# A change to a kernel

A Trainium2 kernel in raw Bass. Each change is traced through the code before it is run; then its result is given, and at the end why.

## The inputs

The reference program's inputs, by name, type and shape:

~~~text
x: float32 [2048, 128]
adj: int32 [2048, 2048]
L0_gnn_W: float32 [128, 128]
L0_gnn_b_W: float32 [128]
L0_gnn_a_vec: float32 [256]
L0_gnn_b_a: float32 [1]
L0_ffn_Wr: float32 [128, 64]
L0_ffn_br: float32 [64]
L0_ffn_W1: float32 [64, 128, 256]
L0_ffn_b1: float32 [64, 256]
L0_ffn_W2: float32 [64, 256, 128]
L0_ffn_b2: float32 [64, 128]
~~~

## The kernel

This version passes the check below. Parts that the changes do not touch are left out, as marked.

~~~python
# ... lines 1 to 25 stand in the diff
    SLOPE = 0.2
    PENALTY = -(2.0 ** 53)
# ... lines 28 to 30 left out
    with ctx:
        def sb(name, shape, dt=F32):
            return ctx.enter_context(nc.sbuf_tensor(name, shape, dt))
        def sem(name):
# ... lines 35 to 52 stand in the diff
        ones = sb("ones", [P, P], BF16)
        iota_e = sb("iota_e", [P, E])
        iota_i = sb("iota_i", [P, E], I32)
        pidx_i = sb("pidx_i", [P, 1], I32)
# ... lines 57 to 74 stand in the diff
        ve = sb("ve", [P, T])
        rstd = sb("rstd", [P, T])
        st2 = sb("st2", [P, T, 6])
        mv2 = sb("mv2", [P, T, 2])
        ve2 = sb("ve2", [P, T])
        rstd2 = sb("rstd2", [P, T])
# ... lines 81 to 86 left out
        lg = sb("lg", [P, GRP, E])
        top8 = sb("top8", [P, GRP, 8])
        idx8 = sb("idx8", [P, GRP, 8], U32)
        idxf = sb("idxf", [P, GRP, TOPK])
        hot = sb("hot", [P, TOPK, GRP, E])
        both = sb("both", [P, T, E], BF16)
        cnt = sb("cnt", [P, NG + 1, E], BF16)
        cnt_t = sb("cnt_t", [P, 2, E], BF16)
# ... lines 95 to 118 stand in the diff
        t_last = sb("t_last", [P, 1])
# ... lines 120 to 147 stand in the diff
        d_put = sem("d_put")
        s_const = sem("s_const")
        s_pool = sem("s_pool")
        s_fill = sem("s_fill")
# ... lines 152 to 158 left out
        s_was = sem("s_was")
# ... lines 160 to 163 left out
        s_pen = sem("s_pen")
        s_z = sem("s_z")
# ... lines 166 to 170 left out
        s_lk = sem("s_lk")
        s_pt = sem("s_pt")
        s_ea = sem("s_ea")
        s_o = sem("s_o")
# ... lines 175 to 179 left out
        s_rstd2 = sem("s_rstd2")
        s_row = sem("s_row")
        s_x2t = sem("s_x2t")
        s_x2s = sem("s_x2s")
# ... lines 184 to 186 left out
        s_gd = sem("s_gd")
        s_ge = sem("s_ge")
        s_gate = sem("s_gate")
        s_hot = sem("s_hot")
        s_both = sem("s_both")
        s_cnt = sem("s_cnt")
        s_rk = sem("s_rk")
        s_pos = sem("s_pos")
        s_comb = sem("s_comb")
        s_pl = sem("s_pl")
        s_ct = sem("s_ct")
        s_cts = sem("s_cts")
        s_b2 = sem("s_b2")
        s_base = sem("s_base")
# ... lines 201 to 207 stand in the diff
        e_xts = sem("e_xts")
        e_h = sem("e_h")
        e_ha = sem("e_ha")
        e_hb = sem("e_hb")
        e_y = sem("e_y")
        e_ys = sem("e_ys")
        e_id = sem("e_id")
        d_z = [sem(f"d_z{i}") for i in range(4)]
# ... lines 216 to 222 stand in the diff
        def hp(u, b):
            return bank[2 + 2 * b + u % 2][:, 0:P]
        def yp(u):
            return bank[6 + u % 2][:, 0:D]
        def low(t):
            return adj_r[:, t % 4, :].bitcast(F32)
# ... lines 229 to 263 stand in the diff
            for c in range(4):
                for k in range(TOPK):
                    sp.dma_start(zl[:, k, 4 * c:4 * c + 4, :], zt[:, k, 4 * c:4 * c + 4, :]).then_inc(d_z[c], 16)
            ot = out.rearrange("(t p) d -> p t d", p=P)
            for c in range(4):
                sp.wait_ge(s_f2, c + 1)
                sp.dma_start(ot[:, 4 * c:4 * c + 4, :], xs[:, 4 * c:4 * c + 4, :]).then_inc(d_out, 16)
            sp.wait_ge(d_out, 64)
        @block.gpsimd
        def _(pool):
            def link(ins, n=[0]):
                n[0] += 1
                ins.then_inc(s_pl, 1)
                pool.wait_ge(s_pl, n[0])
            pool.memset(expo[:, :], -0.5)
# ... lines 279 to 285 stand in the diff
            link(pool.memset(ones[:, :], 1.0))
            pool.affine_select(out=before[:, :], in_=ones[:, :], compare_op=ALU.is_gt, fill=0.0,
                               base=0, pattern=[[1, P]], channel_multiplier=-1).then_inc(s_pool, 1)
            pool.affine_select(out=upto[:, :], in_=ones[:, :], compare_op=ALU.is_ge, fill=0.0,
                               base=0, pattern=[[1, P]], channel_multiplier=-1).then_inc(s_pool, 1)
# ... lines 291 to 295 left out
            pool.memset(cnt[:, 0, :], 0.0).then_inc(s_pool, 1)
            pool.wait_ge(s_stat, 1)
            pool.tensor_tensor(rstd[:, :], ve[:, :], expo[:, :], ALU.pow).then_inc(s_rstd, 1)
            def rstd_of(t):
                pool.wait_ge(s_mv2, t + 1)
# ... lines 301 to 338 stand in the diff
                pool.wait_ge(e_ys, u + 1)
                pool.wait_ge(e_id, u + 1)
                pool.indirect_dma_start(result[:, :], bass.IndirectOffsetOnAxis(store_row[:, u:u + 1], 0),
                                        ys[:, u, :], None, bounds_check=limit, oob_is_err=False).then_inc(e_put[u], 16)
            tile = pool.alloc_register("tiles_stored")
            pool.reg_mov(tile, U + 1)
            with pool.Fori(1, TILES // U) as i:
                for u in range(U):
                    pool.wait_ge(e_ys, tile)
                    pool.wait_ge(e_id, tile)
                    pool.reg_add(tile, tile, 1)
                    pool.indirect_dma_start(result[:, :], bass.IndirectOffsetOnAxis(store_row[:, u:u + 1], 0),
# ... lines 351 to 365 stand in the diff
            for b in range(4):
                act.wait_ge(s_tr, b + 1)
                act.activation(trow[:, 512 * b:512 * b + 512], bank[b][:, :], ACT.Copy).then_inc(s_trs, 1)
            def scores(t):
                if t == 0:
                    act.wait_ge(s_s8, 1)
                act.wait_ge(s_z, t + 1)
                act.activation(r8[:, t:t + 1], tmax[:, t:t + 1], ACT.Relu, bias=s8[:, t:t + 1], scale=1.0 - SLOPE).then_inc(s_rv, 1)
                act.activation(v2[:, t:t + 1], tmax[:, t:t + 1], ACT.Copy, scale=-SLOPE).then_inc(s_rv, 1)
                act.wait_ge(s_rv, 2 * (t + 1))
                act.activation(c_lo[:, t:t + 1], r8[:, t:t + 1], ACT.Identity, bias=v2[:, t:t + 1], scale=-1.0).then_inc(s_lo, 1)
                act.wait_ge(s_lo, t + 1)
                act.activation(low(t), z_r[:, t % 3, :], ACT.Identity, bias=c_lo[:, t:t + 1], scale=SLOPE).then_inc(s_low, 1)
                act.activation(c_hi[:, t:t + 1], c_lo[:, t:t + 1], ACT.Identity, bias=s8[:, t:t + 1]).then_inc(s_hi, 1)
            def evac(t):
                for b in range(4):
                    act.wait_ge(s_pt, 4 * t + b + 1)
                    if t >= 2:
# ... lines 384 to 425 stand in the diff
            def link(ins):
# ... lines 427 to 433 stand in the diff
            for t in range(T):
                if t % 4 == 0:
                    dve.wait_ge(d_x[t // 4], 16)
# ... lines 437 to 440 left out
            link(ins)
            dve.tensor_scalar(ve[:, :], mv[:, :, 1], EPS, None, ALU.add).then_inc(s_stat, 1)
# ... lines 443 to 451 stand in the diff
                    ins.then_inc(s_norm, 1)
            def h_evac(c):
                dve.wait_ge(s_h, c + 1)
                dve.tensor_tensor(h[:, 2 * c:2 * c + 2, 0:D + 1],
                                  bank[(c + 4) % 8][:, 0:2 * (D + 1)].rearrange("p (t d) -> p t d", t=2),
                                  hbias[:, :].rearrange("p (t d) -> p t d", t=1).to_broadcast([P, 2, D + 1]),
# ... lines 458 to 476 stand in the diff
                dve.wait_ge(s_hi, t + 1)
                z = z_r[:, t % 3, :]
                dve.scalar_tensor_tensor(z, z, c_hi[:, t:t + 1], low(t), ALU.add, ALU.max).then_inc(s_lk, 1)
            def residual(t):
                dve.wait_ge(s_o, t + 1)
                dve.reciprocal(rinv[:, t:t + 1], OB[t % 2][:, D + 1:D + 2]).then_inc(s_ri, 1)
                dve.wait_ge(s_ri, t + 1)
                dve.scalar_tensor_tensor(xs[:, t, :], OB[t % 2][:, 0:D], rinv[:, t:t + 1], xs[:, t, :],
                                         ALU.mult, ALU.add).then_inc(s_x1, 1)
                dve.wait_ge(s_x1, t + 1)
# ... lines 487 to 561 stand in the diff
            dve.tensor_copy(crow[:, :], M1[:, E:2 * E])
            link(dve.tensor_scalar(ci2[:, :], ci[:, :], P.bit_length() - 1, None, ALU.arith_shift_right))
            link(dve.tensor_copy(ntf[:, :], ci2[:, :]))
            dve.tensor_copy(ntrep[:, :], ntf[:, :].to_broadcast([E, P])).then_inc(s_tt, 1)
# ... lines 566 to 577 left out
            dve.tensor_scalar(t_ec[:, :], t_e[:, :], float(E - 1), None, ALU.min)
            link(dve.tensor_tensor(t_start[:, :], t_k[:, :], t_last[:, :], ALU.min))
            dve.tensor_copy(t_vals[:, 0:1], t_ec[:, :])
# ... lines 581 to 611 stand in the diff
                dve.tensor_tensor(xc, xc, zl[:, 1, 4 * c:4 * c + 4, :], ALU.add).then_inc(s_f2, 1)
        @block.tensor
        def _(pe):
# ... lines 615 to 617 left out
            pe.matmul(bank[6][:, 0:1], bwrep[:, :], a_sum[:, :], start=True, stop=True).then_inc(s_wa, 1)
# ... lines 619 to 624 left out
            pe.wait_ge(s_was, 1)
            for b in range(4):
                pe.wait_ge(s_xTs, b + 1)
                pe.matmul(bank[b][:, :], a2w[:, :], xhT[:, 512 * b:512 * b + 512], start=True, stop=True).then_inc(s_tr, 1)
# ... lines 629 to 636 left out
            def turn(t):
                pe.wait_ge(s_lk, t + 1)
                for b in range(4):
# ... lines 640 to 646 left out
                    ins.then_inc(s_pt, 1)
            def attend(t):
                if t >= 2:
                    pe.wait_ge(s_x1, t - 1)
                for j in range(T):
                    b = j // CB
                    if j % CB == 0:
                        pe.wait_ge(s_ea, 4 * t + b + 1)
# ... lines 655 to 717 stand in the diff
            ins.then_inc(s_tp, 1)
            def take(u, w, read=None):
                pe.wait_ge(e_r[u], w)
# ... lines 721 to 734 stand in the diff
                pe.wait_ge(e_hb, n)
                if read is not None:
                    pe.wait_ge(e_ys, read)
                for b in range(HB):
                    ins = pe.matmul(yp(u), hT[:, u, b, :], e[b], start=(b == 0), stop=(b == HB - 1))
                ins.then_inc(e_y, 1)
            def w2_of(e):
# ... lines 742 to 765 stand in the diff
    from concourse.bass_utils import run_bass_kernel_spmd
# ... lines 767 to 783 stand in the diff
    arrays = {k: np.ascontiguousarray(v) for k, v in arrays.items()}
# ... lines 785 to 790 left out
~~~

## The check

Each version is built for the chip and then run in the instruction-level simulator with its race detector on. The run must end, and the outputs must be finite and agree with the reference within bounds. A version can fail by a data race, a semaphore race, a deadlock, NaN or inf, wrong values, a read of memory that it has not written, or a refusal by the build. The simulator fills memory that was never written with NaN and refuses most reads of bytes that still belong to an earlier tile.

## Change 1, to the kernel above

~~~diff
--- before.py
+++ after.py
@@ -1,25 +1,28 @@
 from contextlib import ExitStack
 import concourse.bass as bass
 from concourse import mybir
-def build(nc, x, adj, w, w_t, b_w, a_vec, b_a, wr, br, w1b, w2, b2, out):
+def build(nc, x, adj, weights, biases, w1b, w2, b2, out):
     F32, BF16, I32, U32 = mybir.dt.float32, mybir.dt.bfloat16, mybir.dt.int32, mybir.dt.uint32
     ALU, ACT = mybir.AluOpType, mybir.ActivationFunctionType
     AX = mybir.AxisListType
     P = 128
     N, D = x.shape
     T = N // P
-    E = wr.shape[1]
+    E = b2.shape[0]
     HID = w2.shape[2] * P
     HB = HID // P
     TOPK = 2
     GRP = 4
-    NG = T // GRP
+    START = [0, 4, 8, 12, 14, T]
+    NG = len(START) - 1
+    SIZE = [START[q + 1] - START[q] for q in range(NG)]
     CB = 4
     W1W = HID + HB
     ROW = D + 2
     ID_COL, GATE_COL = D, D + 1
     MAX_TILES = TOPK * N // P + E - 1
-    U = 4
+    U = 6
+    UW = 3
     TILES = -(-MAX_TILES // U) * U
     assert TILES <= P
     EPS = 1e-5
@@ -35,18 +38,43 @@
             return ctx.enter_context(nc.semaphore(name))
         table = nc.dram_tensor("table", (E * N, ROW), F32, kind="Internal").ap()
         result = nc.dram_tensor("result", (TOPK * N, D), F32, kind="Internal").ap()
-        adj_r = sb("adj_r", [P, 4, N], I32)
-        z_r = sb("z_r", [P, 3, N])
-        pen = sb("pen", [P, N], BF16)
-        pt_r = sb("pt_r", [P, 2, T, P])
-        trow = sb("trow", [P, N])
-        h = sb("h", [P, T, D + 2])
+        arena = sb("arena", [P, 12 * N + 2 * T])
+        def carver(at):
+            def carve(width, *dims):
+                view = arena[:, at[0]:at[0] + width]
+                at[0] += width
+                return view
+            return carve
+        carve = carver([0])
+        adj_r = carve(4 * N).bitcast(I32).rearrange("p (s n) -> p s n", s=4)
+        z_r = carve(3 * N).rearrange("p (s n) -> p s n", s=3)
+        pt_r = carve(2 * T * P).rearrange("p (s t i) -> p s t i", s=2, t=T)
+        trow = carve(N)
+        h = carve(T * (D + 2)).rearrange("p (t d) -> p t d", t=T)
+        pen = carve(N).bitcast(BF16).rearrange("p (s n) -> p s n", s=2)
+        carve = carver([0])
+        w1a = carve(E * W1W).rearrange("p (e w) -> p e w", e=E)
+        rows_in = carve(U * ROW).rearrange("p (u w) -> p u w", u=U)
+        xgT = carve(U * P).rearrange("p (u i) -> p u i", u=U)
+        hT = carve(U * HB * P).rearrange("p (u b i) -> p u b i", u=U, b=HB)
+        ys = carve(U * D).rearrange("p (u d) -> p u d", u=U)
+        w1s = carve(UW * W1W).rearrange("p (u w) -> p u w", u=UW)
+        t_rep = carve(3 * P).rearrange("p (k i) -> p k i", k=3)
+        etab = carve(2 * P).bitcast(I32).rearrange("p (k i) -> p k i", k=2)
+        skip = carve(P)
+        crow, strow, tg, t_hot = (carve(E) for _ in range(4))
+        t_junk = carve(2 * E).rearrange("p (k e) -> p k e", k=2)
+        combT = carve(T * P)[0:E, :]
+        zl = arena[:, 0:2 * N].rearrange("p (k t d) -> p k t d", k=TOPK, t=T)
+        xh, xhT = z_r[:, 0, :].rearrange("p (t d) -> p t d", t=T), z_r[:, 1, :]
         s8 = sb("s8", [P, T])
+        fill = sb("fill", [P, ROW])
         xs = sb("xs", [P, T, D])
         w2s = sb("w2s", [P, E, HB, D])
         store_row = sb("store_row", [P, U], I32)
-        rows_out = sb("rows_out", [P, NG, GRP, TOPK, ROW])
+        rows_out = sb("rows_out", [P, T, TOPK, ROW])
         x2T = sb("x2T", [P, GRP * P])
+        a2rep, bwrep, a2w = (x2T[:, k * P:(k + 1) * P] for k in range(3))
         ident = sb("ident", [P, P])
         before = sb("before", [P, P], BF16)
         upto = sb("upto", [P, P], BF16)
@@ -57,18 +85,12 @@
         pidx = sb("pidx", [P, 1])
         ids = sb("ids", [P, T, TOPK], I32)
         expo = sb("expo", [P, T])
-        w_s = sb("w_s", [P, D])
-        wt_s = sb("wt_s", [P, D + 1])
-        a_s = sb("a_s", [P, 2])
+        wts = sb("wts", [P, 2 * D + E + 4])
+        w_s, wt_s, wr_s = wts[:, 0:D], wts[:, D:2 * D + 1], wts[:, 2 * D + 1:2 * D + 1 + E]
+        a_s, bw_c = wts[:, 2 * D + 1 + E:2 * D + 3 + E], wts[:, 2 * D + 3 + E:2 * D + 4 + E]
         a_sum = sb("a_sum", [P, 1])
-        a2rep = sb("a2rep", [P, P])
-        bwrep = sb("bwrep", [P, P])
-        a2w = sb("a2w", [P, P])
-        bw_c = sb("bw_c", [P, 1])
-        hbias = sb("hbias", [P, D + 1])
-        ba_s = sb("ba_s", [P, 1])
-        wr_s = sb("wr_s", [P, E])
-        br_s = sb("br_s", [P, E])
+        bss = sb("bss", [P, D + 1 + E])
+        hbias, br_s = bss[:, 0:D + 1], bss[:, D + 1:D + 1 + E]
         b2_s = sb("b2_s", [E, D])
         st = sb("st", [P, T, 6])
         mv = sb("mv", [P, T, 2])
@@ -95,24 +117,19 @@
         rk = sb("rk", [P, TOPK, GRP, E])
         rank = sb("rank", [P, TOPK, GRP])
         posf = sb("posf", [P, TOPK, GRP])
-        pos = sb("pos", [P, NG, TOPK, GRP], I32)
+        pos = sb("pos", [P, T, TOPK], I32)
         gd = sb("gd", [P, GRP])
         ge = sb("ge", [P, GRP])
         gs = sb("gs", [P, GRP])
         gate = sb("gate", [P, TOPK, GRP])
-        cm = sb("cm", [P, TOPK, GRP, E])
+        cm = rk
+        nm2 = sb("nm2", [P, T])
         comb = sb("comb", [P, T, E])
-        crow = sb("crow", [P, E])
         ci = sb("ci", [E, 1], I32)
         ci2 = sb("ci2", [E, 1], I32)
         ntf = sb("ntf", [E, 1])
         ntrep = sb("ntrep", [E, P], BF16)
-        erow = sb("erow", [P, E])
-        strow = sb("strow", [P, E])
-        tg = sb("tg", [P, E])
         t_e = sb("t_e", [P, 1])
-        t_hot = sb("t_hot", [P, E])
-        t_junk = sb("t_junk", [P, 2, E])
         t_c = sb("t_c", [P, 1])
         t_s = sb("t_s", [P, 1])
         t_k = sb("t_k", [P, 1])
@@ -120,28 +137,10 @@
         t_start = sb("t_start", [P, 1])
         t_ec = sb("t_ec", [P, 1])
         t_vals = sb("t_vals", [P, 3])
-        z_flat = z_r[:, :, :].rearrange("p s n -> p (s n)")
-        ends = [0]
-        def carve(width):
-            ends.append(ends[-1] + U * width)
-            return z_flat[:, ends[-2]:ends[-1]].rearrange("p (u w) -> p u w", u=U)
-        w1s = carve(W1W)
-        rows_in = carve(ROW)
-        xgT = carve(P)
-        hT = carve(HB * P).rearrange("p u (b i) -> p u b i", b=HB)
-        ys = carve(D)
-        rest = z_flat[:, ends[-1]:ends[-1] + 6 * P].rearrange("p (k i) -> p k i", k=6)
-        t_rep, etab, skip = rest[:, 0:3, :], rest[:, 3:5, :].bitcast(I32), rest[:, 5, :]
-        xh = z_r[:, 0, :].rearrange("p (t d) -> p t d", t=T)
-        xhT = z_r[:, 1, :]
-        fill = z_r[:, 2, 0:ROW]
-        combT = adj_r[0:E, 2, :].bitcast(F32)
-        zl = adj_r[:, 0:2, :].bitcast(F32).rearrange("p k (t d) -> p k t d", t=T)
         bank = [ctx.enter_context(nc.psum_tensor(f"bank{i}", [P, 512], F32)) for i in range(8)]
         OB, M0, M1 = bank[4:6], bank[6], bank[7]
         d_x = [sem(f"d_x{i}") for i in range(4)]
         d_small = sem("d_small")
-        d_br = sem("d_br")
         d_w2 = sem("d_w2")
         d_adj = [sem(f"d_adj{i}") for i in range(4)]
         d_fill = sem("d_fill")
@@ -201,7 +200,6 @@
         s_tp = sem("s_tp")
         s_tt = sem("s_tt")
         s_tab = sem("s_tab")
-        e_w = [sem(f"e_w{i}") for i in range(U)]
         e_r = [sem(f"e_r{i}") for i in range(U)]
         e_put = [sem(f"e_put{i}") for i in range(U)]
         e_xt = sem("e_xt")
@@ -216,7 +214,10 @@
         s_f1 = sem("s_f1")
         s_f2 = sem("s_f2")
         d_out = sem("d_out")
-        SMALL = 9 * 16
+        d_w1 = sem("d_w1")
+        s_nm2 = sem("s_nm2")
+        s_eng = sem("s_eng")
+        e_wc = sem("e_wc")
         block = ctx.enter_context(nc.Block())
         def xp(u):
             return bank[u % 2][:, 0:P]
@@ -229,35 +230,45 @@
         @block.sync
         def _(sp):
             xt = x.rearrange("(t p) d -> p t d", p=P)
-            sp.dma_start(xs[:, 0:4, :], xt[:, 0:4, :]).then_inc(d_x[0], 16)
-            sp.dma_start(adj_r[:, 0, :], adj[0:P, :]).then_inc(d_adj[0], 16)
-            for c in range(1, 4):
+            for c in range(4):
                 sp.dma_start(xs[:, 4 * c:4 * c + 4, :], xt[:, 4 * c:4 * c + 4, :]).then_inc(d_x[c], 16)
-            for t in range(1, T):
+            FILLS = 8
+            padded = table.rearrange("(e n) w -> n e w", e=E)[0:P, :, :]
+            for t in range(T):
                 if t >= 4:
                     sp.wait_ge(s_lk, t - 3)
                 sp.dma_start(adj_r[:, t % 4, :], adj[t * P:(t + 1) * P, :]).then_inc(d_adj[t % 4], 16)
-                if t == 4:
-                    sp.wait_ge(s_fill, 3)
-                    sp.dma_start(table.rearrange("(e n) w -> n e w", e=E)[0:P, :, :],
-                                 fill.rearrange("p (e w) -> p e w", e=1).to_broadcast([P, E, ROW])
-                                 ).then_inc(d_fill, 16)
-            sp.dma_start(w2s[:, :, :, :], w2).then_inc(d_w2, 16)
+                if 4 <= t < 4 + FILLS:
+                    e0, ne = (t - 4) * (E // FILLS), E // FILLS
+                    if t == 4:
+                        sp.wait_ge(s_fill, 3)
+                    sp.dma_start(padded[:, e0:e0 + ne, :],
+                                 fill[:, :].rearrange("p (e w) -> p e w", e=1).to_broadcast([P, ne, ROW])).then_inc(d_fill, 16)
+                if t >= 12:
+                    e0, ne = (t - 12) * (E // 4), E // 4
+                    sp.dma_start(w2s[:, e0:e0 + ne, :, :], w2[:, e0:e0 + ne, :, :]).then_inc(d_w2, 16)
+            CH = 8
+            for c in range(E // CH):
+                last = (c + 1) * CH * W1W
+                if last <= 4 * N:
+                    sp.wait_ge(s_lk, T)
+                elif last <= 7 * N:
+                    sp.wait_ge(s_pt, 4 * T)
+                else:
+                    sp.wait_ge(s_o, T)
+                sp.dma_start(w1a[:, c * CH:(c + 1) * CH, :], w1b[:, c * CH:(c + 1) * CH, :]).then_inc(d_w1, 16)
             sp.wait_ge(s_tab, 3)
             for u in range(U):
                 if u == 0:
                     sp.wait_ge(d_put, 16 * TOPK * T)
-                e = sp.value_load(etab[0:1, 0, u:u + 1], min_val=0, max_val=E - 1)
                 r = sp.value_load(etab[0:1, 1, u:u + 1], min_val=0, max_val=E * N - P)
                 sp.dma_start(rows_in[:, u, :], table[bass.ds(r, P), :]).then_inc(e_r[u], 16)
-                sp.dma_start(w1s[:, u, :], w1b[bass.ds(e, 1), :, :].rearrange("e p w -> p (e w)")).then_inc(e_w[u], 16)
             with sp.Fori(1, TILES // U) as i:
                 for u in range(U):
-                    e = sp.value_load(etab[0:1, 0, bass.ds(i * U + u, 1)], min_val=0, max_val=E - 1)
                     r = sp.value_load(etab[0:1, 1, bass.ds(i * U + u, 1)], min_val=0, max_val=E * N - P)
-                    sp.wait_ge(e_put[u], i * 16)
+                    sp.wait_ge(e_ys, i * U + (u + 1 - U))
+                    sp.wait_ge(e_id, i * U + (u + 1 - U))
                     sp.dma_start(rows_in[:, u, :], table[bass.ds(r, P), :]).then_inc(e_r[u], 16)
-                    sp.dma_start(w1s[:, u, :], w1b[bass.ds(e, 1), :, :].rearrange("e p w -> p (e w)")).then_inc(e_w[u], 16)
             for u in range(U):
                 sp.wait_ge(e_put[u], 16 * (TILES // U))
             zt = result.rearrange("(k t p) d -> p k t d", k=TOPK, p=P)
@@ -279,7 +290,7 @@
             link(pool.memset(ident[:, :], 0.0))
             pool.affine_select(out=ident[:, :], in_=ident[:, :], compare_op=ALU.not_equal, fill=1.0,
                                base=0, pattern=[[-1, P]], channel_multiplier=1).then_inc(s_const, 1)
-            pool.memset(fill, 0.0).then_inc(s_fill, 1)
+            pool.memset(fill[:, :], 0.0).then_inc(s_fill, 1)
             pool.wait_ge(s_fill, 1)
             pool.memset(fill[:, ID_COL:ID_COL + 1].bitcast(I32), SKIP).then_inc(s_fill, 2)
             pool.memset(h[:, :, D + 1:D + 2], 1.0).then_inc(s_pool, 1)
@@ -301,38 +312,46 @@
                 pool.tensor_scalar(ve2[:, t:t + 1], mv2[:, t, 1:2], EPS, None, ALU.add).then_inc(s_ve2, 1)
                 pool.wait_ge(s_ve2, t + 1)
                 pool.tensor_tensor(rstd2[:, t:t + 1], ve2[:, t:t + 1], expo[:, 0:1], ALU.pow).then_inc(s_rstd2, 1)
+                pool.wait_ge(s_rstd2, t + 1)
+                pool.tensor_scalar(nm2[:, t:t + 1], mv2[:, t, 0:1], rstd2[:, t:t + 1], -1.0, ALU.mult, ALU.mult).then_inc(s_nm2, 1)
             def counts(q):
                 pool.wait_ge(s_both, q + 1)
-                b = both[:, q * GRP:(q + 1) * GRP, :]
-                link(pool.tensor_tensor(cnt_t[:, :, :], b[:, 0:2, :], b[:, 2:4, :], ALU.add))
-                link(pool.tensor_tensor(cnt_t[:, 0, :], cnt_t[:, 0, :], cnt_t[:, 1, :], ALU.add))
+                b = both[:, START[q]:START[q + 1], :]
+                n = SIZE[q] // 2
+                last = pool.tensor_tensor(cnt_t[:, 0:n, :], b[:, 0:n, :], b[:, n:2 * n, :], ALU.add)
+                if n == 2:
+                    link(last)
+                    last = pool.tensor_tensor(cnt_t[:, 0, :], cnt_t[:, 0, :], cnt_t[:, 1, :], ALU.add)
+                link(last)
                 pool.tensor_tensor(cnt[:, q + 1, :], cnt[:, q, :], cnt_t[:, 0, :], ALU.add).then_inc(s_cnt, 1)
-            def place(t):
-                q, g = t // GRP, t % GRP
+            def place(q, t):
                 pool.wait_ge(s_pos, q + 1)
                 for k in range(TOPK):
-                    pool.indirect_dma_start(table[:, :], bass.IndirectOffsetOnAxis(pos[:, q, k, g:g + 1], 0),
-                                            rows_out[:, q, g, k, :], None).then_inc(d_put, 16)
+                    pool.indirect_dma_start(table[:, :], bass.IndirectOffsetOnAxis(pos[:, t, k:k + 1], 0),
+                                            rows_out[:, t, k, :], None).then_inc(d_put, 16)
             def combine(q):
-                pool.wait_ge(s_gate, q + 1)
+                n = SIZE[q]
                 for k in range(TOPK):
-                    ins = pool.tensor_tensor(cm[:, k, :, :], hot[:, k, :, :],
-                                             gate[:, k, :].rearrange("p (g e) -> p g e", e=1).to_broadcast([P, GRP, E]), ALU.mult)
+                    ins = pool.tensor_tensor(cm[:, k, 0:n, :], hot[:, k, 0:n, :],
+                                             gate[:, k, 0:n].rearrange("p (g e) -> p g e", e=1).to_broadcast([P, n, E]), ALU.mult)
                 link(ins)
-                pool.tensor_tensor(comb[:, GRP * q:GRP * q + GRP, :], cm[:, 0, :, :], cm[:, 1, :, :], ALU.add).then_inc(s_comb, 1)
+                pool.tensor_tensor(comb[:, START[q]:START[q + 1], :], cm[:, 0, 0:n, :], cm[:, 1, 0:n, :], ALU.add).then_inc(s_comb, 1)
             for s in range(3, T + 12):
                 if 0 <= s - 3 < T:
                     rstd_of(s - 3)
-                if s == 12:
-                    pool.wait_ge(d_fill, 16)
+                if s == START[1] + 9:
+                    pool.wait_ge(d_fill, 16 * 8)
                 for q in range(NG):
-                    if s == GRP * q + 10:
+                    z = START[q + 1]
+                    if s == z + 7:
                         counts(q)
-                    if s == GRP * q + 12:
-                        place(GRP * q)
-                        combine(q)
-                    if GRP * q + 12 < s < GRP * q + 12 + GRP:
-                        place(s - 12)
+                    if s == z + 9:
+                        place(q, START[q])
+                        if q < NG - 1:
+                            combine(q)
+                    if z + 9 < s < z + 9 + SIZE[q]:
+                        place(q, START[q] + s - (z + 9))
+            combine(NG - 1)
             limit = pool.alloc_register("last_result_row")
             pool.reg_mov(limit, TOPK * N - 1)
             for u in range(U):
@@ -351,15 +370,9 @@
                                             ys[:, u, :], None, bounds_check=limit, oob_is_err=False).then_inc(e_put[u], 16)
         @block.scalar
         def _(act):
-            for dst, src in ((w_s[:, :], w), (wt_s[:, 0:D], w_t),
-                             (a_s[:, :], a_vec),
-                             (bw_c[:, :], b_w.rearrange("(p o) -> p o", o=1)),
-                             (hbias[:, 0:D], b_w.rearrange("(o d) -> o d", o=1).to_broadcast([P, D])),
-                             (ba_s[:, :], b_a.rearrange("(o d) -> o d", o=1).to_broadcast([P, 1])),
-                             (wr_s[:, :], wr),
-                             (br_s[:, :], br.rearrange("(o d) -> o d", o=1).to_broadcast([P, E])),
-                             (b2_s[:, :], b2)):
-                act.dma_start(dst, src).then_inc(d_small, 16)
+            act.dma_start(wts[:, :], weights).then_inc(d_small, 16)
+            act.dma_start(bss[:, :], biases.to_broadcast([P, D + 1 + E])).then_inc(d_small, 16)
+            act.dma_start(b2_s[:, :], b2).then_inc(d_small, 16)
             for b in range(4):
                 act.wait_ge(s_xT, b + 1)
                 act.activation(xhT[:, 512 * b:512 * b + 512], bank[b][:, :], ACT.Copy).then_inc(s_xTs, 1)
@@ -384,42 +397,54 @@
                         act.wait_ge(s_o, t - 1)
                     act.activation(pt_r[:, t % 2, CB * b:CB * b + CB, :].rearrange("p c i -> p (c i)"),
                                    bank[b][:, :], ACT.Exp).then_inc(s_ea, 1)
+            def norm(t):
+                act.wait_ge(s_nm2, t + 1)
+                act.activation(rows_out[:, t, :, 0:D],
+                               xs[:, t, :].rearrange("p (k d) -> p k d", k=1).to_broadcast([P, TOPK, D]),
+                               ACT.Identity, bias=nm2[:, t:t + 1], scale=rstd2[:, t:t + 1]).then_inc(s_row, 1)
             def route_a(q):
                 act.wait_ge(s_x2t, q + 1)
-                act.activation(x2T[:, :], M0[:, :], ACT.Copy).then_inc(s_x2s, 1)
+                n = SIZE[q] * P
+                act.activation(x2T[:, 0:n], M0[:, 0:n], ACT.Copy).then_inc(s_x2s, 1)
             def route_b(q):
+                n = SIZE[q]
                 act.wait_ge(s_gd, q + 1)
-                act.activation(ge[:, :], gd[:, :], ACT.Exp).then_inc(s_ge, 1)
-            def route_c(q):
-                act.wait_ge(s_ct, q + 1)
-                act.activation(combT[:, GRP * P * q:GRP * P * (q + 1)], bank[q][0:E, :], ACT.Copy).then_inc(s_cts, 1)
-            for s in range(T + 9):
+                act.activation(ge[:, 0:n], gd[:, 0:n], ACT.Exp).then_inc(s_ge, 1)
+            for s in range(T + 12):
                 if s < T:
                     scores(s)
                 if 1 <= s <= T:
                     evac(s - 1)
+                if 0 <= s - 4 < T:
+                    norm(s - 4)
                 for q in range(NG):
-                    if s == GRP * q + 9:
+                    if s == START[q + 1] + 5:
                         route_a(q)
-                    if s == GRP * q + 11:
+                    if s == START[q + 1] + 8:
                         route_b(q)
-            for q in range(NG):
-                route_c(q)
             def relu(u, n):
                 act.wait_ge(e_h, n)
-                act.activation(hT[:, u, 0, :], hp(u, 0), ACT.Relu, bias=w1s[:, u, HID:HID + 1]).then_inc(e_ha, 1)
-            def weigh(u, n):
+                act.activation(hT[:, u, 0, :], hp(u, 0), ACT.Relu, bias=w1s[:, u % UW, HID:HID + 1]).then_inc(e_ha, 1)
+            def weigh(u, n, stored=None):
                 act.wait_ge(e_y, n)
+                if stored is not None:
+                    act.wait_ge(e_put[u], stored)
                 act.activation(ys[:, u, :], yp(u), ACT.Copy, scale=rows_in[:, u, GATE_COL:GATE_COL + 1]).then_inc(e_ys, 1)
+            relu(0, 1)
             for u in range(U):
-                relu(u, u + 1)
-                if u:
-                    weigh(u - 1, u)
-            with act.Fori(1, TILES // U) as i:
+                relu((u + 1) % U, u + 2)
+                weigh(u, u + 1)
+            with act.Fori(1, TILES // U - 1) as i:
                 for u in range(U):
-                    relu(u, i * U + (u + 1))
-                    weigh((u - 1) % U, i * U + u)
-            weigh(U - 1, TILES)
+                    relu((u + 1) % U, i * U + (u + 2))
+                    weigh(u, i * U + (u + 1), i * 16)
+            for u in range(U):
+                if u < U - 1:
+                    relu(u + 1, TILES - U + u + 2)
+                weigh(u, TILES - U + u + 1, 16 * (TILES // U - 1))
+            for q in range(NG):
+                act.wait_ge(s_ct, q + 1)
+                act.activation(combT[:, START[q] * P:START[q + 1] * P], bank[q][0:E, 0:SIZE[q] * P], ACT.Copy).then_inc(s_cts, 1)
         @block.vector
         def _(dve):
             chain = [0]
@@ -427,7 +452,7 @@
                 chain[0] += 1
                 ins.then_inc(s_dve, 1)
                 dve.wait_ge(s_dve, chain[0])
-            dve.wait_ge(d_small, SMALL)
+            dve.wait_ge(d_small, 16 * 3)
             dve.tensor_copy(a2rep[:, :], a_s[:, 1:2].to_broadcast([P, P]))
             dve.tensor_copy(bwrep[:, :], bw_c[:, 0:1].to_broadcast([P, P]))
             dve.tensor_tensor(a_sum[:, :], a_s[:, 0:1], a_s[:, 1:2], ALU.add).then_inc(s_prep, 1)
@@ -443,9 +468,8 @@
             dve.wait_ge(s_wa, 1)
             dve.tensor_copy(a2w[:, :], bank[4][:, 0:P])
             dve.tensor_copy(wt_s[:, D:D + 1], bank[5][:, 0:1])
-            dve.tensor_tensor(hbias[:, D:D + 1], bank[6][:, 0:1], ba_s[:, :], ALU.add).then_inc(s_was, 1)
+            dve.tensor_tensor(hbias[:, D:D + 1], bank[6][:, 0:1], hbias[:, D:D + 1], ALU.add).then_inc(s_was, 1)
             dve.wait_ge(s_rstd, 1)
-            dve.wait_ge(s_fill, 3)
             for t in range(T):
                 ins = dve.tensor_scalar(xh[:, t, :], xs[:, t, :], mv[:, t, 0:1], rstd[:, t:t + 1], ALU.subtract, ALU.mult)
                 if t % 4 == 3:
@@ -458,19 +482,17 @@
                                   ALU.add).then_inc(s_hs, 1)
             def penalty(t):
                 dve.wait_ge(d_adj[t % 4], 16 * (t // 4 + 1))
-                if t >= 1:
-                    dve.wait_ge(s_z, t)
-                dve.tensor_scalar(pen[:, :], adj_r[:, t % 4, :], 0, PENALTY, ALU.is_le, ALU.mult).then_inc(s_pen, 1)
+                if t >= 2:
+                    dve.wait_ge(s_z, t - 1)
+                dve.tensor_scalar(pen[:, t % 2, :], adj_r[:, t % 4, :], 0, PENALTY, ALU.is_le, ALU.mult).then_inc(s_pen, 1)
             def scores(t):
                 if t == 0:
                     dve.wait_ge(s_trs, 4)
                     dve.wait_ge(s_h, 8)
-                if t == 2:
-                    dve.wait_ge(d_fill, 16)
                 if t >= 3:
                     dve.wait_ge(s_pt, 4 * (t - 2))
                 dve.wait_ge(s_pen, t + 1)
-                dve.tensor_tensor_reduce(out=z_r[:, t % 3, :], in0=pen[:, :], in1=trow[:, :], scale=1.0,
+                dve.tensor_tensor_reduce(out=z_r[:, t % 3, :], in0=pen[:, t % 2, :], in1=trow[:, :], scale=1.0,
                                          scalar=LOWEST, op0=ALU.add, op1=ALU.max, accum_out=tmax[:, t:t + 1]).then_inc(s_z, 1)
             def leaky(t):
                 dve.wait_ge(s_low, t + 1)
@@ -487,75 +509,69 @@
                 dve.bn_stats(st2[:, t, :], xs[:, t, :]).then_inc(s_st2, 1)
                 dve.wait_ge(s_st2, t + 1)
                 dve.bn_aggr(mv2[:, t, :], st2[:, t, :]).then_inc(s_mv2, 1)
-            def norm(t):
-                q, g = t // GRP, t % GRP
-                dve.wait_ge(s_rstd2, t + 1)
-                if g == 0 and q == 0:
-                    dve.wait_ge(s_pool, 4)
-                dve.tensor_scalar(rows_out[:, q, g, :, 0:D],
-                                  xs[:, t, :].rearrange("p (k d) -> p k d", k=1).to_broadcast([P, TOPK, D]),
-                                  mv2[:, t, 0:1], rstd2[:, t:t + 1], ALU.subtract, ALU.mult).then_inc(s_row, 1)
             def top2(q):
+                n = SIZE[q]
                 dve.wait_ge(s_lgp, q + 1)
-                link(dve.tensor_tensor(lg[:, :, :], M1[:, 0:GRP * E].rearrange("p (g e) -> p g e", g=GRP),
-                                       br_s[:, :].rearrange("p (g e) -> p g e", g=1).to_broadcast([P, GRP, E]), ALU.add))
-                for g in range(GRP):
+                link(dve.tensor_tensor(lg[:, 0:n, :], M1[:, 0:n * E].rearrange("p (g e) -> p g e", g=n),
+                                       br_s[:, :].rearrange("p (g e) -> p g e", g=1).to_broadcast([P, n, E]), ALU.add))
+                for g in range(n):
                     ins = dve.max(top8[:, g, :], lg[:, g, :])
                 link(ins)
-                dve.tensor_tensor(gd[:, :], top8[:, :, 1], top8[:, :, 0], ALU.subtract).then_inc(s_gd, 1)
-                for g in range(GRP):
+                dve.tensor_tensor(gd[:, 0:n], top8[:, 0:n, 1], top8[:, 0:n, 0], ALU.subtract).then_inc(s_gd, 1)
+                for g in range(n):
                     ins = dve.max_index(idx8[:, g, :], top8[:, g, :], lg[:, g, :])
                 link(ins)
-                link(dve.tensor_copy(idxf[:, :, :], idx8[:, :, 0:TOPK]))
+                link(dve.tensor_copy(idxf[:, 0:n, :], idx8[:, 0:n, 0:TOPK]))
                 if q >= 1:
                     dve.wait_ge(s_comb, q)
                 for k in range(TOPK):
-                    ins = dve.tensor_tensor(hot[:, k, :, :],
-                                            iota_e[:, :].rearrange("p (g e) -> p g e", g=1).to_broadcast([P, GRP, E]),
-                                            idxf[:, :, k:k + 1].to_broadcast([P, GRP, E]), ALU.is_equal)
+                    ins = dve.tensor_tensor(hot[:, k, 0:n, :],
+                                            iota_e[:, :].rearrange("p (g e) -> p g e", g=1).to_broadcast([P, n, E]),
+                                            idxf[:, 0:n, k:k + 1].to_broadcast([P, n, E]), ALU.is_equal)
                 link(ins)
-                dve.tensor_tensor(both[:, q * GRP:(q + 1) * GRP, :], hot[:, 0, :, :], hot[:, 1, :, :], ALU.add).then_inc(s_both, 1)
+                dve.tensor_tensor(both[:, START[q]:START[q + 1], :], hot[:, 0, 0:n, :], hot[:, 1, 0:n, :], ALU.add).then_inc(s_both, 1)
             def place(q):
+                n = SIZE[q]
+                rows = slice(START[q], START[q + 1])
                 dve.wait_ge(s_ge, q + 1)
-                link(dve.tensor_scalar(gs[:, :], ge[:, :], 1.0, None, ALU.add))
-                link(dve.reciprocal(gate[:, 0, :], gs[:, :]))
-                dve.tensor_tensor(gate[:, 1, :], ge[:, :], gate[:, 0, :], ALU.mult).then_inc(s_gate, 1)
+                link(dve.tensor_scalar(gs[:, 0:n], ge[:, 0:n], 1.0, None, ALU.add))
+                link(dve.reciprocal(gate[:, 0, 0:n], gs[:, 0:n]))
+                dve.tensor_tensor(gate[:, 1, 0:n], ge[:, 0:n], gate[:, 0, 0:n], ALU.mult).then_inc(s_gate, 1)
                 dve.wait_ge(s_rk, q + 1)
                 for k in range(TOPK):
-                    ins = dve.tensor_tensor(rk[:, k, :, :], M1[:, 256:256 + GRP * E].rearrange("p (g e) -> p g e", g=GRP),
-                                            hot[:, k, :, :], ALU.mult)
+                    ins = dve.tensor_tensor(rk[:, k, 0:n, :], M1[:, 256:256 + n * E].rearrange("p (g e) -> p g e", g=n),
+                                            hot[:, k, 0:n, :], ALU.mult)
                 link(ins)
-                link(dve.tensor_reduce(rank[:, :, :], rk[:, :, :, :], AX.X, ALU.add))
-                link(dve.scalar_tensor_tensor(posf[:, :, :], idxf[:, :, :].rearrange("p g k -> p k g"), float(N),
-                                              rank[:, :, :], ALU.mult, ALU.add))
+                link(dve.tensor_reduce(rank[:, :, 0:n], rk[:, :, 0:n, :], AX.X, ALU.add))
+                link(dve.scalar_tensor_tensor(posf[:, :, 0:n], idxf[:, 0:n, :].rearrange("p g k -> p k g"), float(N),
+                                              rank[:, :, 0:n], ALU.mult, ALU.add))
                 dve.wait_ge(s_gate, q + 1)
-                dve.tensor_copy(rows_out[:, q, :, :, ID_COL].bitcast(I32), ids[:, GRP * q:GRP * q + GRP, :])
-                dve.tensor_copy(rows_out[:, q, :, :, GATE_COL], gate[:, :, :].rearrange("p k g -> p g k"))
-                dve.tensor_copy(pos[:, q, :, :], posf[:, :, :]).then_inc(s_pos, 1)
+                dve.tensor_copy(rows_out[:, rows, :, ID_COL].bitcast(I32), ids[:, rows, :])
+                dve.tensor_copy(rows_out[:, rows, :, GATE_COL], gate[:, :, 0:n].rearrange("p k g -> p g k"))
+                dve.tensor_copy(pos[:, rows, :].rearrange("p g k -> p k g"), posf[:, :, 0:n]).then_inc(s_pos, 1)
             def base(q):
                 dve.wait_ge(s_b2, q + 1)
-                xq = xs[:, GRP * q:GRP * q + GRP, :].rearrange("p g d -> p (g d)")
-                dve.tensor_tensor(xq, xq, bank[q][:, :], ALU.add).then_inc(s_base, 1)
+                xq = xs[:, START[q]:START[q + 1], :].rearrange("p g d -> p (g d)")
+                dve.tensor_tensor(xq, xq, bank[q][:, 0:SIZE[q] * P], ALU.add).then_inc(s_base, 1)
             penalty(0)
             for c in range(8):
                 h_evac(c)
             dve.wait_ge(s_hs, 8)
             dve.tensor_scalar(s8[:, :], h[:, :, D], 1.0 - SLOPE, None, ALU.mult).then_inc(s_s8, 1)
-            for s in range(T + 9):
+            dve.wait_ge(s_pool, 4)
+            for s in range(T + 12):
                 if s < T:
-                    if s >= 1:
-                        penalty(s)
                     scores(s)
+                if s + 1 < T:
+                    penalty(s + 1)
                 if 1 <= s <= T:
                     leaky(s - 1)
-                if 0 <= s - 4 < T:
-                    norm(s - 4)
                 if 0 <= s - 3 < T:
                     residual(s - 3)
                 for q in range(NG):
-                    if s == GRP * q + 10:
+                    if s == START[q + 1] + 7:
                         top2(q)
-                    if s == GRP * q + 12:
+                    if s == START[q + 1] + 9:
                         place(q)
             dve.wait_ge(s_tp, 1)
             link(dve.tensor_scalar(ci[:, :], M1[0:E, 0:1], float(P - 1), None, ALU.add))
@@ -581,31 +597,46 @@
             dve.scalar_tensor_tensor(t_vals[:, 1:2], t_ec[:, :], float(N), t_start[:, :], ALU.mult, ALU.add)
             link(dve.tensor_tensor(t_vals[:, 2:3], t_k[:, :], t_start[:, :], ALU.subtract))
             dve.tensor_copy(t_rep[:, :, :], t_vals[:, :].rearrange("p (k o) -> p k o", o=1).to_broadcast([P, 3, P])).then_inc(s_tt, 1)
-            for q in range(NG):
-                base(q)
             dve.wait_ge(s_tp, 3)
             dve.tensor_copy(etab[:, :, :], M1[:, 0:2 * P].rearrange("p (k o) -> p k o", k=2)).then_inc(s_tab, 1)
             dve.tensor_scalar(skip[:, :], M1[:, 2 * P:3 * P], pidx[:, :], float(SKIP), ALU.is_gt, ALU.mult).then_inc(s_tab, 2)
-            def take(u, n, t):
+            def copy_w1(u, e, read=None):
+                if read is not None:
+                    dve.wait_ge(e_h, read)
+                    dve.wait_ge(e_ha, read)
+                    dve.wait_ge(e_hb, read)
+                dve.tensor_copy(w1s[:, u % UW, :], w1a[:, bass.ds(e, 1), :].rearrange("p e w -> p (e w)")).then_inc(e_wc, 1)
+            def take(u, n, t, stored=None):
                 dve.wait_ge(e_xt, n)
                 dve.tensor_copy(xgT[:, u, :], xp(u)).then_inc(e_xts, 1)
+                if stored is not None:
+                    dve.wait_ge(e_put[u], stored)
                 dve.tensor_tensor(store_row[:, u:u + 1], rows_in[:, u, ID_COL:ID_COL + 1].bitcast(I32), skip[:, t],
                                   ALU.add).then_inc(e_id, 1)
             def relu(u, n):
                 dve.wait_ge(e_h, n)
-                dve.tensor_scalar(hT[:, u, 1, :], hp(u, 1), w1s[:, u, HID + 1:HID + 2], 0.0, ALU.add, ALU.max).then_inc(e_hb, 1)
+                dve.tensor_scalar(hT[:, u, 1, :], hp(u, 1), w1s[:, u % UW, HID + 1:HID + 2], 0.0, ALU.add, ALU.max).then_inc(e_hb, 1)
+            def expert(t):
+                return dve.value_load(etab[0:1, 0, t], min_val=0, max_val=E - 1)
             dve.wait_ge(s_tab, 3)
+            dve.wait_ge(d_w1, 16 * (E // 8))
             for u in range(U):
+                copy_w1(u, expert(slice(u, u + 1)), u - 2 if u >= UW else None)
                 take(u, u + 1, slice(u, u + 1))
                 if u:
                     relu(u - 1, u)
             with dve.Fori(1, TILES // U) as i:
                 for u in range(U):
-                    take(u, i * U + (u + 1), bass.ds(i * U + u, 1))
+                    copy_w1(u, expert(bass.ds(i * U + u, 1)), i * U + (u - 2))
+                    take(u, i * U + (u + 1), bass.ds(i * U + u, 1), i * 16)
                     relu((u - 1) % U, i * U + u)
             relu(U - 1, TILES)
+            for q in range(NG):
+                base(q)
             for c in range(4):
                 dve.wait_ge(d_z[c], 32)
+                if c == 0:
+                    dve.wait_ge(s_base, NG)
                 xc = xs[:, 4 * c:4 * c + 4, :]
                 dve.tensor_tensor(xc, xc, zl[:, 0, 4 * c:4 * c + 4, :], ALU.add).then_inc(s_f1, 1)
                 dve.wait_ge(s_f1, c + 1)
@@ -655,63 +686,49 @@
                     ins = pe.matmul(OB[t % 2][:, 0:D + 2], pt_r[:, t % 2, j, :], h[:, j, :], start=(j == 0), stop=(j == T - 1))
                 ins.then_inc(s_o, 1)
             def route_a(q):
-                pe.wait_ge(s_row, GRP * (q + 1))
+                pe.wait_ge(s_row, START[q + 1])
                 if q >= 1:
                     pe.wait_ge(s_x2s, q)
-                for g in range(GRP):
-                    ins = pe.transpose(M0[:, P * g:P * g + P], rows_out[:, q, g, 0, 0:D], ident[:, :])
+                for g in range(SIZE[q]):
+                    ins = pe.transpose(M0[:, P * g:P * g + P], rows_out[:, START[q] + g, 0, 0:D], ident[:, :])
                 ins.then_inc(s_x2t, 1)
             def route_b(q):
                 pe.wait_ge(s_x2s, q + 1)
                 if q >= 1:
                     pe.wait_ge(s_pos, q)
-                for g in range(GRP):
+                for g in range(SIZE[q]):
                     ins = pe.matmul(M1[:, E * g:E * g + E], x2T[:, P * g:P * g + P], wr_s[:, :], start=True, stop=True)
                 ins.then_inc(s_lgp, 1)
             def route_c(q):
                 pe.wait_ge(s_both, q + 1)
                 if q >= 1:
                     pe.wait_ge(s_cnt, q)
-                    pe.wait_ge(s_pos, q)
-                for g in range(GRP):
-                    rows = [(before, both[:, GRP * q + g, :]), (ones, cnt[:, q, :])] + [(ones, both[:, GRP * q + j, :]) for j in range(g)]
+                for g in range(SIZE[q]):
+                    rows = [(before, both[:, START[q] + g, :]), (ones, cnt[:, q, :])]
+                    rows += [(ones, both[:, START[q] + j, :]) for j in range(g)]
                     for n, (lt, r) in enumerate(rows):
                         ins = pe.matmul(M1[:, 256 + E * g:256 + E * g + E], lt[:, :], r, start=(n == 0), stop=(n == len(rows) - 1))
                 ins.then_inc(s_rk, 1)
-            def route_d(q):
-                pe.wait_ge(s_comb, q + 1)
-                for g in range(GRP):
-                    ins = pe.transpose(bank[q][0:E, P * g:P * g + P], comb[:, GRP * q + g, :], ident[:, :])
-                ins.then_inc(s_ct, 1)
-            def route_e(q):
-                pe.wait_ge(s_cts, q + 1)
-                for g in range(GRP):
-                    ins = pe.matmul(bank[q][:, P * g:P * g + P], combT[:, P * (GRP * q + g):P * (GRP * q + g + 1)], b2_s[:, :], start=True, stop=True)
-                ins.then_inc(s_b2, 1)
-            for s in range(T + 9):
+            for s in range(T + 12):
                 if s < T:
                     turn(s)
                 if 1 <= s <= T:
                     attend(s - 1)
                 for q in range(NG):
-                    if s == GRP * q + 8:
+                    if s == START[q + 1] + 4:
                         route_a(q)
-                    if s == GRP * q + 9:
+                    if s == START[q + 1] + 5:
                         route_b(q)
-                    if s == GRP * q + 10:
+                    if s == START[q + 1] + 7:
                         route_c(q)
             pe.wait_ge(s_cnt, NG)
             pe.wait_ge(s_pos, NG)
             total = cnt[:, NG, :]
             pe.matmul(M1[0:E, 0:1], total, ones[:, 0:1], start=True, stop=True)
             pe.matmul(M1[:, E:2 * E], ones[:, :], total, start=True, stop=True).then_inc(s_tp, 1)
-            for q in range(NG):
-                route_d(q)
             pe.wait_ge(s_tt, 1)
             pe.matmul(M1[:, 2 * E:3 * E], ntrep[:, :], upto[0:E, 0:E], start=True, stop=True)
             pe.matmul(M1[:, 3 * E:4 * E], ntrep[:, :], before[0:E, 0:E], start=True, stop=True).then_inc(s_tp, 1)
-            for q in range(NG):
-                route_e(q)
             pe.wait_ge(s_tt, 2)
             for k in range(3):
                 ins = pe.matmul(M1[:, P * k:P * k + P], t_rep[:, k, :], ident[:, :], start=True, stop=True)
@@ -721,14 +738,14 @@
                 if read is not None:
                     pe.wait_ge(e_xts, read)
                 pe.transpose(xp(u), rows_in[:, u, 0:D], ident[:, :]).then_inc(e_xt, 1)
-            def up(u, n, w, read=None):
-                pe.wait_ge(e_w[u], w)
+            def up(u, n, read=None):
+                pe.wait_ge(e_wc, n)
                 pe.wait_ge(e_xts, n)
                 if read is not None:
                     pe.wait_ge(e_ha, read)
                     pe.wait_ge(e_hb, read)
                 for b in range(HB):
-                    ins = pe.matmul(hp(u, b), w1s[:, u, P * b:P * b + P], xgT[:, u, :], start=True, stop=True)
+                    ins = pe.matmul(hp(u, b), w1s[:, u % UW, P * b:P * b + P], xgT[:, u, :], start=True, stop=True)
                 ins.then_inc(e_h, 1)
             def down(u, n, e, read=None):
                 pe.wait_ge(e_ha, n)
@@ -742,24 +759,35 @@
                 return [w2s[:, bass.ds(e, 1), b, :].rearrange("p e d -> p (e d)") for b in range(HB)]
             def expert(t):
                 return pe.value_load(etab[0:1, 0, t], min_val=0, max_val=E - 1)
-            pe.wait_ge(d_w2, 16)
+            pe.wait_ge(d_w2, 16 * 4)
             pe.wait_ge(s_tab, 3)
-            pe.wait_ge(s_base, NG)
             for s in range(U):
                 take(s, 16, s - 1 if s >= 2 else None)
                 if s >= 1:
-                    up(s - 1, s, 16, s - 2 if s >= 3 else None)
+                    up(s - 1, s, s - 2 if s >= 3 else None)
                 if s >= 2:
                     down(s - 2, s - 1, w2_of(expert(slice(s - 2, s - 1))))
             with pe.Fori(1, TILES // U) as i:
                 for u in range(U):
                     e = expert(bass.ds(i * U + (u - 2), 1))
                     take(u, i * 16 + 16, i * U + (u - 1))
-                    up((u - 1) % U, i * U + u, i * 16 + (16 if u else 0), i * U + (u - 2))
+                    up((u - 1) % U, i * U + u, i * U + (u - 2))
                     down((u - 2) % U, i * U + (u - 1), w2_of(e), i * U + (u - 3))
-            up(U - 1, TILES, 16 * (TILES // U), TILES - 2)
+            up(U - 1, TILES, TILES - 2)
             down(U - 2, TILES - 1, w2_of(expert(slice(TILES - 2, TILES - 1))), TILES - 3)
             down(U - 1, TILES, w2_of(expert(slice(TILES - 1, TILES))), TILES - 2)
+            pe.wait_ge(e_ys, TILES)
+            for q in range(NG):
+                pe.wait_ge(s_comb, q + 1)
+                for g in range(SIZE[q]):
+                    ins = pe.transpose(bank[q][0:E, P * g:P * g + P], comb[:, START[q] + g, :], ident[:, :])
+                ins.then_inc(s_ct, 1)
+            for q in range(NG):
+                pe.wait_ge(s_cts, q + 1)
+                for g in range(SIZE[q]):
+                    t = START[q] + g
+                    ins = pe.matmul(bank[q][:, P * g:P * g + P], combT[:, P * t:P * t + P], b2_s[:, :], start=True, stop=True)
+                ins.then_inc(s_b2, 1)
 def kernel(**inputs):
     import numpy as np
     import concourse.bacc as bacc
@@ -767,17 +795,13 @@
     a = {k: np.asarray(v) for k, v in inputs.items()}
     e, d, hid = a["L0_ffn_W1"].shape
     b1 = a["L0_ffn_b1"].reshape(e, hid // 128, 128).transpose(0, 2, 1)
+    w, av = a["L0_gnn_W"], a["L0_gnn_a_vec"].reshape(2, d)
     arrays = {
         "x": a["x"],
         "adj": a["adj"],
-        "w": a["L0_gnn_W"],
-        "w_t": a["L0_gnn_W"].T,
-        "b_w": a["L0_gnn_b_W"],
-        "a_vec": a["L0_gnn_a_vec"].reshape(2, d).T,
-        "b_a": a["L0_gnn_b_a"],
-        "wr": a["L0_ffn_Wr"],
-        "br": a["L0_ffn_br"],
-        "w1b": np.concatenate([a["L0_ffn_W1"], b1], axis=2),
+        "weights": np.concatenate([w, w.T, np.zeros((d, 1), w.dtype), a["L0_ffn_Wr"], av.T, a["L0_gnn_b_W"][:, None]], axis=1),
+        "biases": np.concatenate([a["L0_gnn_b_W"], a["L0_gnn_b_a"], a["L0_ffn_br"]])[None, :],
+        "w1b": np.concatenate([a["L0_ffn_W1"], b1], axis=2).transpose(1, 0, 2),
         "w2": a["L0_ffn_W2"].reshape(e, hid // 128, 128, d).transpose(2, 0, 1, 3),
         "b2": a["L0_ffn_b2"],
     }
~~~

### Trace

**Step 1. The diff in order.**
- Signature: packed `weights`, `biases`. E comes from `b2`. START = [0,4,8,12,14,16], NG = 5, U = 6, UW = 3.
- `arena` replaces adj_r, z_r, pt_r, trow, h, pen. A second carving holds w1a, rows_in, xgT, hT, ys, w1s, tables, combT. `zl`, xh, xhT are views, and `fill` stands alone.
- a2rep, bwrep, a2w lie in x2T, and `cm = rk`. wts and bss are packed; nm2 is new; erow, d_br, SMALL and e_w go.
- SP: fill in 8 DMAs, w2 in 4, w1a in 8; row loads wait on e_ys and e_id.
- Pool: nm2, variable groups, `combine` without s_gate, the last one after the loop.
- ACT: three small DMAs, `norm`, relu one tile ahead, combT at the end.
- DVE: double pen, penalty one step ahead, `copy_w1`, base at the end.
- PE: groups by START, e_wc, the b2 product at the end.

**Step 2. Sizes.** N=2048, T=16, D=128. `256 + GRP * E` within a 512-column bank fits E=64, taken here; HID=256, W1W=258. First carving in words: adj_r to 8192, z_r 14336, pt_r 18432, trow 20480, h 22560, pen 24608, exactly `12 * N + 2 * T`. Second: w1a 16512, rows_in 17292, xgT 18060, hT 19596, ys 20364, w1s 21138, t_rep 21522, etab 21778, skip 21906, four E-rows 22162, t_junk 22290, combT 24338. Both fit. Growth: arena +4096 bytes, fill 520, cnt 128, nm2 and store_row 72. Removed: 1536 (a2 trio), 2048 (cm), 1280 (E-rows), 512 (t_junk). Net shrinkage, so space closes.

**Step 3. Packed inputs.** Width D+D+1+E+2+1 = 2D+E+4 matches wts, and the offsets match the concatenate order. bss puts b_a at column D, where `hbias[:, D:D+1]` is added in place. d_small reaches 48, and DVE waits `16 * 3`.

**Step 4. Does w1a land on live bytes?** Chunks are 2064 words. c=0..2 end at 6192 and wait s_lk 16: the last leaky has read low(15). c=3..5 end at 12384 or below and wait `s_pt, 4 * T`, after every turn. c=6 and 7 wait s_o 16, after pt_r is read. DVE waits d_w1 128 = 8 DMAs. Closed by those three branches.

**Step 5. Other reuse.** crow, t_rep, etab, skip and w1s are DVE writes in the old trow/h; DVE passed `s_o` 16 in residual(15). rows_in, xgT and hT follow s_tab 3. combT covers old h and pen, written by ACT after its last weigh. zl covers w1a 0..4096: SP first waits every e_put, which follows e_ys, e_y, e_h and e_wc 96. x2T holds a2w until the trow matmuls; ACT waits s_tr before its first route_a.

**Step 6. Score loop.** penalty(t) writes pen[t%2] after s_z t-1, so scores(t-2) is finished. At s=7, penalty(8) needs adj 8, whose DMA waits s_lk 5, and leaky(4) ran at s=5. fill is out of z_r, so dropping the d_fill and s_fill waits on DVE is sound. scores(0) overwrites xh after s_trs 4 and s_h 8.

**Step 7. Fill and place.** SP issues 8 fills at t=4..11; Pool waits 128 at s=13, before place(0). The last fill needs s_lk 8, which needs nothing from Pool's later work.

**Step 8. Do the short groups deadlock?** PE at s=19: route_c(2), then route_b(3), which waits s_pos 3. DVE place(2) at s=21 needs s_rk 3 (just issued) and s_ge 3, from ACT route_b(2) at s=20. ACT before that does route_a(3) at 19, fed by PE at 18. PE at 21: route_c(3), then route_b(4) waiting s_pos 4. place(3) at DVE 23 needs s_ge 4 from ACT 22; ACT 21 needs PE route_a(4) at 20, already passed. DVE at 23 does place(3), then top2(4), which waits s_comb 4; Pool at 23 does place and combine(3) before counts(4). All ranges reach s=27. No cycle.

**Step 9. cm over rk.** combine(q) writes rk's bytes. Pool place(q) has waited s_pos q+1, after rk's reduce was linked and s_gate was met. The next rk write follows top2's `dve.wait_ge(s_comb, q)`. Also route_c dropped s_pos, but route_b(q) on the same queue waited it.

**Step 10. norm on ACT.** bias is -mean*rstd, scale is rstd, both `[P,1]`; nm2 follows s_rstd2. Algebra agrees; rounding differs by fp32 ulps. The row columns reach the scatter through s_row, PE, DVE and s_pos.

**Step 11. Does the six-tile prologue lose a yp wait?** With U=6, downs n=1..4 run without `read`. down(3) writes bank 6, which weigh(0,1) reads. down(3) waits e_ha 3, incremented by `relu(2,3)`. ACT order is relu(0,1), relu(1,2), weigh(0,1), relu(2,3). The Trainium skill states that ScalarE's queue is strict FIFO; that in-order finish is also what the passing a2rep/bwrep copies under one s_prep need. down(4) waits e_ha 4, after weigh(1,2). Bank 7 closes alike.

**Step 12. w1s with three slots.** copy for count n waits e_h, e_ha, e_hb at n-3: u=3 waits 1; i=1,u=0 waits 4; i=15,u=5 waits 93. DVE has by then done relu n-2, so it does not wait on itself. PE up(n) waits e_wc n. Slot u%3 is consistent since 6 is a multiple of 3.

**Step 13. Tile loop liveness.** TILES=96. ACT relus: 1+6+84+5=96; weighs 6+84+6=96. relu(n+1) before weigh(n) needs up(n+1), behind down(n-1), which needs e_ys n-3: earlier. DVE take(n) needs the store of n-6; SP's reload needs e_ys and e_id n-6. The tail up(96) follows down(94), needing e_ys 92. Stores use e_put i*16 before ys and store_row are rewritten.

**Step 14. Tail.** PE waits e_ys 96, so banks 0..4 are drained (e_xts, e_ha and e_hb were waited too). s_ct, s_cts, s_b2 and s_base reach 5; DVE waits s_base 5 before the sums.

**Step 15. Names.** erow, d_br and SMALL appear in no printed line that remains; the lines left out around t_e cannot be checked. The widening `bitcast(BF16)` doubles 2048 to 4096, as its rearrange needs; the Trainium skill does not say how views cast.

**Step 16. Forecast.** No fault stands. The riskiest new access is the prologue down(3) onto bank 6, closed by `pe.wait_ge(e_ha, n)` with ACT's weigh-before-relu order. Residual doubt lies in that implicit ordering and in the unseen lines. The version is expected to pass.

Verdict before the run: it passes the check (chance of passing: 80 in 100).

### Result

The version passed the check.

## Why change 1 passed

A near version failed with a data race:

~~~text
RaceCondition: Single-core race (core 0)
WRITE(arena) without proper synchronization with prior op READ(arena) which is DVE instruction #335, but this WRITE is only synchronized with DVE instructions through #333.
Prior Instruction I-1830 : DVE TensorScalarPtr wait:S[e_h]>=1 out=[dt.float32@arena_set+18188:[[24608, 128], [1, 128]]] in=[dt.float32@bank4_set:[[512, 128], [1, 128]], dt.float32@arena_set+20621:[[24608, 128], [1, 1]], 0] op0=AluOpType.add reverse0=False op1=AluOpType.max reverse1=False apply_transpose=False is_tensor_scalar_addr=False is_scalar_tensor_tensor=False is_tensor_tensor_scan=False negate_second_output=False  update:S[e_hb]++1
[cut]
~~~

From that version to this one:

~~~diff
--- before.py
+++ after.py
@@ -605,4 +605,5 @@
                     dve.wait_ge(e_h, read)
                     dve.wait_ge(e_ha, read)
+                    dve.wait_ge(e_hb, read)
                 dve.tensor_copy(w1s[:, u % UW, :], w1a[:, bass.ds(e, 1), :].rearrange("p e w -> p (e w)")).then_inc(e_wc, 1)
             def take(u, n, t, stored=None):
~~~

The place most easily broken is the reuse of the three `w1s` slots. `copy_w1` for count n overwrites slot `u % UW`, last used by count n-3. That slot has three readers: the PE matmuls (signalled by e_h), the ACT relu bias (e_ha) and the DVE relu's `w1s[:, u % UW, HID + 1:HID + 2]` (e_hb). All three waits stand, each with `read` = n-3.

The near version lacks only `dve.wait_ge(e_hb, read)`. Its named prior read is the DVE relu of count 1: it waits e_h 1, updates e_hb and reads arena word 20621, which is 20364 + 257, the second bias column of slot 0. The printed part of the message does not name the writing instruction; likely it is `copy_w1` at u = 3, the first reuse of slot 0. Synchronisation through #333 would be the `xgT` copy of count 2, likely inherited when relu(1, 2) waited e_h, because `up` waits e_xts. It falls short of #335.

The deciding rule comes from the message: program order on DVE does not order the later write behind the read; a wait or an explicit drain must. The Trainium skill shows same-engine read-after-write to be unsafe without a semaphore, and describes a DRAIN between DVE ops; it reports no measurement of this write-after-read. Chip behaviour without the wait: not run.

The trace in hindsight. None of the steps fails. Step 12 decided the case: it listed e_h, e_ha and e_hb at n-3 and worked the trips to 1, 4 and 93, all of which recount correctly. It noted that DVE itself runs that relu, but only to rule out DVE waiting on itself; it did not say that the e_hb wait is needed although queue order makes it look redundant. The final step ranked the `yp` bank in the prologue as riskier instead. The pass settles for the checker the doubt that step 16 states about step 11's ACT order behind e_ha, and step 15's left-out lines around `t_e` and the bitcast widening. It settles nothing about the chip.

To carry over. When a change makes a buffer slot be rewritten by an engine that also reads it, list every reader of the slot, and check that the writer waits on its own engine's earlier read too, since this checker does not take queue order for it.
